# A change to a kernel

A Trainium2 kernel in raw Bass. Each change is traced through the code before it is run; then its result is given, and at the end why.

## The inputs

From the reference program:

~~~python
kernel_name = 'mk_gnn_preln_d2_gnn_r64_76b543'
~~~

The reference program's inputs, by name, type and shape:

~~~text
x: float32 [50000, 256]
src: int32 [12500]
dst: int32 [12500]
edge_attr_16: float32 [12500, 16]
edge_attr_4: float32 [12500, 4]
L0_gnn_W: float32 [256, 256]
L0_gnn_b: float32 [256]
L1_gnn_W_up0: float32 [64, 64]
L1_gnn_W_up1: float32 [64, 64]
L1_gnn_M1: float32 [16, 64]
L1_gnn_M2: float32 [64, 64]
L1_gnn_M3: float32 [64, 64]
L1_gnn_M4: float32 [64, 256]
L1_gnn_W_lin0: float32 [64, 64]
L1_gnn_W_lin1: float32 [64, 64]
L1_gnn_Wsc0: float32 [64, 64]
L1_gnn_Wsc1: float32 [64, 64]
L1_gnn_Wc0: float32 [64, 5]
L1_gnn_Wc1: float32 [64, 4]
L1_gnn_WB0: float32 [64, 64]
L1_gnn_WB1: float32 [64, 64]
L1_gnn_gamma0: float32 [64]
L1_gnn_beta0: float32 [64]
L1_gnn_gamma1: float32 [64]
~~~

## The kernel

This version passes the check below. Parts that the changes do not touch are left out, as marked.

~~~python
from contextlib import ExitStack
import concourse.bass as bass
from concourse import mybir
ALU = mybir.AluOpType
ACT = mybir.ActivationFunctionType
F32 = mybir.dt.float32
BF16 = mybir.dt.bfloat16
F16 = mybir.dt.float16
I32 = mybir.dt.int32
P = 128
N = 50000
E = 12500
D = 256
C = 64
R = 16
J = 4
NG = P * J
G = -(-N // NG)
TAIL = N - (G - 1) * NG
TAILP = TAIL // J
T = -(-E // P)
T += T % 2
S = T // 2
LASTP = E - (P - 1) * T
PAD = T - LASTP
ROW = D + 1
EDGES = P * T
EPS = 1e-5
INV3 = 3.0 ** -0.5
XS = 8
NOWHERE = 1 << 20
assert TAIL == TAILP * J and 0 < LASTP < T
class Step:
    def __init__(self, b, u, k, n, unroll, looped=False):
        self.b, self.u, self.k, self.n, self.unroll, self.looped = b, u, k, n, unroll, looped
    def at(self, d=0):
        return self.b * self.unroll + (self.u - d)
    def live(self, d=0):
        assert not self.looped or self.k >= d, "more steps have to come before the loop"
        return 0 <= self.k - d < self.n
    def slot(self, d, m):
        return (self.u - d) % m
    def uses(self, d, m):
        return self.b * (self.unroll // m) + (self.u - d) // m + 1
def run(eng, n, skew, body, first=2, unroll=4):
    hi = n // unroll - (1 if n % unroll == 0 else 0)
    for s in range(first * unroll):
        body(Step(s // unroll, s % unroll, s, n, unroll))
    with eng.Fori(first, hi, 1) as b:
        for u in range(unroll):
            body(Step(b, u, first * unroll + u, n, unroll, looped=True))
    for s in range(hi * unroll, n + skew):
        body(Step(s // unroll, s % unroll, s, n, unroll))
def run_written_out(n, skew, body):
    for s in range(n + skew):
        body(Step(s // 4, s % 4, s, n, 4))
def run_groups(eng, skew, body):
    run(eng, G, skew, body, first=1, unroll=XS)
class Signal:
    def __init__(self, sem, base=0):
        self.sem, self.base = sem, base
def done(eng, sem, s, d=0, per=1):
    if s.live(d):
        eng.wait_ge(sem.sem, s.at(d) * per + (per + sem.base))
def landed(eng, slots, s, d=0, dmas=1):
    if s.live(d):
        one = slots[s.slot(d, len(slots))]
        eng.wait_ge(one.sem, s.uses(d, len(slots)) * (16 * dmas) + one.base)
def all_landed(eng, slots, n, dmas=1):
    for i, one in enumerate(slots):
        eng.wait_ge(one.sem, 16 * dmas * len(range(i, n, len(slots))) + one.base)
def reused(slots, n, count):
    return [Signal(one.sem, one.base + 16 * len(range(i, n, len(slots)))) for i, one in enumerate(slots)][:count]
class Chain:
    def __init__(self, eng, sem, per=0, i=0, marked=0):
        self.eng, self.sem, self.base, self.per, self.k = eng, sem.sem, i * per + sem.base, per, marked
    def mark(self, instruction):
        self.k += 1
        instruction.then_inc(self.sem, 1)
    def wait(self):
        self.eng.wait_ge(self.sem, self.base + self.k)
    def __call__(self, instruction):
        self.mark(instruction)
        self.wait()
    def end(self):
        assert self.k == self.per, self.k
def build(nc, x, src, dst, ea16, ea4, W, b, Wup0, Wup1, M1, M2, M3, M4, Wlin0, Wlin1, Wsc0, Wsc1,
          Wc0, Wc1, WB0, WB1, gamma0, beta0, gamma1, out):
    with ExitStack() as ctx:
        def sb(name, shape, dt=F32):
            return ctx.enter_context(nc.sbuf_tensor(name, shape, dt))
        def sem(name):
            return ctx.enter_context(nc.semaphore(name))
        def sems(name, n):
            return [Signal(sem(f"{name}{i}")) for i in range(n)]
        def named(prefix, names):
            return {n: Signal(sem(f"{prefix}_{n}")) for n in names.split()}
        def after(signals, names):
            return {n: Signal(signals[n].sem, signals[n].base + S) for n in names.split()}
        def dram(name, shape, dt=F32):
            return nc.dram_tensor(name, shape, dt, kind="Internal").ap()
# ... lines 102 to 110 left out
        ones = sb("ones", [P, P])
# ... lines 112 to 183 left out
        sidx = sb("sidx", [P, 4, 2], I32)
        eq = sb("eq", [P, 4, 2, 2 * P])
        difference = x1b[:, 0, 0:4 * P].rearrange("p (a e) -> p a e", a=2)
        eq_junk = sb("eq_junk", [P, 2, 2 * P])
        n_later = sb("n_later", [P, 2])
        coef = sb("coef", [P, 4, 2])
        addb = sb("addb", [P, 4, 2, D])
        dot = sb("dot", [P, 2, C])
        products = sb("products", [P, 2, 3, C])
        outer = sb("outer", [P, 2, 3, C])
        tmp_a = sb("tmp_a", [P, 2, C])
        tmp_b = sb("tmp_b", [P, 2, C])
        mt, bt = (hb[:, a, 0:2, :].rearrange("p j d -> p (j d)") for a in range(2))
        asb, asq = (x1b[:, :, i * 2 * D:(i + 1) * 2 * D].rearrange("p s (a k c) -> p s a k c", a=2, k=4)
                    for i in range(2))
        vv = sb("vv", [P, 2, C])
        term = sb("term", [P, 3, 2, 2, C])
        bsb = sb("bsb", [P, 2, 2, 4, C])
        osb = sb("osb", [P, 2, 2, 2 * D])
        lead_f = sb("lead_f", [P, T])
        lead = sb("lead", [P, T])
        g_sb = sb("g_sb", [P, 2, C + 1])
        z_sb = sb("z_sb", [P, 3, C])
        row_sb = sb("row_sb", [1, 5 * C])
        slot_sum = sb("slot_sum", [P, 5 * C])
        fin = sb("fin", [P, 8, C])
        scale = sb("scale", [P, 4, C])
        centered = h2b[:, :, :, 0:C]
        bias = sb("bias", [P, C])
        bank = [ctx.enter_context(nc.psum_tensor(f"bank{i}", [P, 512], F32)) for i in range(8)]
        gram0, gram1 = bank[4][:, 0:P], bank[4][:, P:2 * P]
        spread = (bank[6], bank[1])
        o_bank = (bank[6], bank[5])
        f_o = big[:, 0:4, 0:2 * D].rearrange("p s (a d) -> p s a d", a=2)
        f_x = big[:, 0:4, 2 * D:4 * D].rearrange("p s (a d) -> p s a d", a=2)
        f_rows = [hb[:, a // 2, a % 2 * 2:a % 2 * 2 + 2, :] for a in range(4)]
        def xj(t, slot, width):
            return t[:, slot, 0:J * width].rearrange("p (j d) -> p j d", j=J)
        def by_component(rows):
            return rows.rearrange("p (c x) -> p x c", x=3)
        def groups(table):
            return (table[0:(G - 1) * NG, :].rearrange("(g p j) d -> g p (j d)", p=P, j=J),
                    table[(G - 1) * NG:N, :].rearrange("(p j) d -> p (j d)", j=J))
        x_groups, out_groups, x1_groups = groups(x), groups(out), groups(x1_tab)
        def group(table, s, d=0):
            return (table[1], TAILP) if s.k - d == G - 1 else (table[0][s.at(d)], P)
        def pair(t, s, d=0):
            return t[:, bass.ds(s.at(d) * 2, 2)]
        def rows_of(index):
            return bass.IndirectOffsetOnAxis(ap=index, axis=0)
        edge_loads, loads, mlp_loads = [], [], []
        for col, e in ((1, dst), (2, src)):
# ... lines 236 to 250 left out
            mlp_loads += [(m_sb[half.start:half.start + R, 0, half], M1), (m_sb[half, 1, half], M2),
                      (m_sb[half, 2, half], M3), (m4_sb[half, :], M4)]
        loads += [(cw[:, 0:5 * C], Wc0.rearrange("c k -> (c k)").partition_broadcast(P)),
                  (cw[:, 5 * C:9 * C], Wc1.rearrange("c k -> (c k)").partition_broadcast(P))]
        loads += [(g_b[:, i, :], w.partition_broadcast(P)) for i, w in enumerate((gamma0, beta0, gamma1))]
        LOADED, MLP_LOADED = 16 * len(loads), 16 * len(mlp_loads)
        EDGES_LOADED = 16 * len(edge_loads)
        CLEARED = 16 * (S + 2)
        pre = named("pre", "dve_chain consts edges mlp inputs prepared b3 claim_cleared cleared deg root dinv dinv_out")
        cnt = named("cnt", "rbf onehot counted turned0 act0 layer1 act1 layer2 act2 layer3 act3 layer4 weights")
        tpw_out = sems("tpw_out", 2)
        p1 = named("p1", "chain_a chain_b chain_m chain_n stats1 root1 norm1 relu1 turned ht xw x1 stats2 root2 norm2 "
                         "relu2 gram")
        x_in, x1_out, claim_out, node_in, win_in = (sems("x_in", XS), sems("x1_out", 2), sems("claim_out", 1), sems("node_in", 1),
                                                   sems("win_in", 1))
        e1 = named("e1", "own others chain_a chain_b chain_c eq sidx coef stats root norm relu turned ht xw v "
                         "merged add")
        e1_got, e1_out = sems("e1_got", 4), sems("e1_out", 1)
        e2 = named("e2", "differences chain_m weighted up gram message")
        e2 |= after(e1, "own others eq sidx stats root norm relu turned ht merged add")
        e2_got, e2_out, tp_in = sems("e2_got", 4), sems("e2_out", 1), sems("tp_in", 2)
        e3 = named("e3", "chain_p chain_l lead m_turned mt a_done a b b_turned bt o_done o summed")
        e3 |= after(e2, "stats root norm relu turned ht")
        e3_got, eo_out, ex_out, msg_got = sems("e3_got", 4), sems("eo_out", 2), sems("ex_out", 4), sems("msg_got", 4)
        fs = named("fs", "chain grams grams_end products z sums var root weights")
        p2 = named("p2", "relu0 chain_p chain_a chain_b stats root norm relu turned ht y out")
        y_in, y_out = reused(x_in, G, XS), sems("y_out", 2)
        f = named("f", "chain rows")
        f_in, f_out = reused(y_in, G, 4), sems("f_out", 4)
        for chain, per in (("chain_a", 1), ("chain_b", 1), ("chain_c", 3)):
            e2[chain] = Signal(e1[chain].sem, S * per)
            if chain != "chain_c":
                e3[chain] = Signal(e1[chain].sem, 2 * S * per)
        n_consts = []
        waited = {nc.gpsimd.engine: sem("waited_pool"), nc.tensor.engine: sem("waited_pe"),
                  nc.vector.engine: sem("waited_dve")}
        def settle(eng):
            eng.sem_inc(waited[eng.engine], 1)
        block = ctx.enter_context(nc.Block())
        @block.gpsimd
        def _(pool):
            g = nc.gpsimd
            n = [0]
            def const(instruction, wait=False):
                n[0] += 1
                instruction.then_inc(pre["consts"].sem, 1)
                if wait:
                    pool.wait_ge(pre["consts"].sem, n[0])
# ... lines 299 to 323 left out
            for t in (up_w, lin_w, sc_w, wb_w, zeros, addb):
                const(g.memset(t[:], 0.0))
            for t in (ones[:], ones_bf[:], h2b[:, :, :, 0:1], h2[:, :, :, 0:1]):
                const(g.memset(t, 1.0))
            const(g.memset(eps_col[:], EPS))
            n_consts.append(n[0])
            def rbf_step(s):
                if s.live():
                    if s.k == 0:
                        pool.wait_ge(pre["consts"].sem, n_consts[1])
                        pool.wait_ge(pre["edges"].sem, EDGES_LOADED)
                    done(pool, cnt["turned0"], s, 2)
                    settle(pool)
                    g.tensor_copy(rbf[:, s.slot(0, 2), :, 0:R],
                                  ea16_sb[:, bass.ds(s.at() * (2 * R), 2 * R)].rearrange("p (a r) -> p a r", a=2)
                                  ).then_inc(cnt["rbf"].sem, 1)
            run(pool, S, 0, rbf_step)
# ... lines 341 to 355 left out
            def winner_step(s):
                t = s.k
                pool.indirect_dma_start(winner_i[:, t:t + 1], None, claim_tab, rows_of(idx3[:, 1, t:t + 1])
                                        ).then_inc(win_in[0].sem, 16)
            all_landed(pool, claim_out, T)
            run_written_out(T, 0, winner_step)
            def gather(got_sems, s, which, table, free):
                landed(pool, got_sems, s, 4, dmas=2)
                free(s)
                for i in range(2):
                    t = 2 * s.k + i
                    pool.indirect_dma_start(xg[:, s.slot(0, 4), i, :], None, table, rows_of(idx3[:, which, t:t + 1])
                                            ).then_inc(got_sems[s.slot(0, 4)].sem, 16)
            def scatter_add(sm, out_sems, s, d, table):
                if s.live(d):
                    done(pool, sm["add"], s, d)
                    done(pool, sm["sidx"], s, d)
                    landed(pool, out_sems, s, d + 1, dmas=2)
                    for i in range(2):
                        pool.indirect_dma_start(table, rows_of(sidx[:, s.slot(d, 4), i:i + 1]),
                                                addb[:, s.slot(d, 4), i, :], None,
                                                compute_op=ALU.add).then_inc(out_sems[0].sem, 16)
            def e1_step(s):
                if s.live():
                    gather(e1_got, s, 1, x, lambda s: done(pool, e1["relu"], s, 4))
                if s.k == 4:
                    all_landed(pool, x1_out, G)
                scatter_add(e1, e1_out, s, 4, x1_tab)
# ... lines 384 to 386 left out
            def e2_step(s):
                if s.live():
                    gather(e2_got, s, 2, x1_tab, lambda s: done(pool, e2["relu"], s, 4))
                scatter_add(e2, e2_out, s, 5, msg_tab)
            pool.wait_ge(pre["cleared"].sem, CLEARED)
            run_written_out(S, 5, e2_step)
            def e3_free(s):
                done(pool, e3["relu"], s, 4)
                landed(pool, ex_out, s, 4)
            def e3_step(s):
                if s.live():
                    gather(e3_got, s, 1, x1_tab, e3_free)
# ... lines 399 to 417 left out
            def f_step(s):
                done(pool, f["rows"], s, 0)
                if s.k == 0:
                    all_landed(pool, y_out, G)
                for i in range(2):
                    t = 2 * s.k + i
                    pool.indirect_dma_start(out, rows_of(final_idx[:, t:t + 1]), f_rows[s.slot(0, 4)][:, i, :],
                                            None, bounds_check=N - 1, oob_is_err=False
                                            ).then_inc(f_out[s.slot(0, 4)].sem, 16)
            pool.wait_ge(e3["lead"].sem, 1)
            run_written_out(S, 0, f_step)
            all_landed(pool, f_out, S, dmas=2)
        @block.sync
        def _(sp):
# ... lines 432 to 442 left out
            def tpw_step(s):
                if s.live(4):
                    done(sp, cnt["weights"], s, 4)
                    sp.dma_start(tpw_tab[s.at(4)], tpb[:, s.slot(4, 2)].rearrange("p a k c -> p (a k c)")
                                 ).then_inc(tpw_out[s.slot(4, 2)].sem, 16)
                if s.live():
                    n = 2 * D
                    sp.dma_start(m[:, bass.ds(s.at() * n, n)], zeros[:, 0:n]).then_inc(pre["cleared"].sem, 16)
            run(sp, S, 4, tpw_step)
            def p1_step(s):
                if s.live():
                    done(sp, p1["x1"], s, XS, per=2)
                    rows, n = group(x_groups, s)
                    sp.dma_start(big[0:n, s.slot(0, XS), 0:J * D], rows).then_inc(x_in[s.slot(0, XS)].sem, 16)
                if s.live(4):
                    done(sp, p1["x1"], s, 4, per=2)
                    rows, n = group(x1_groups, s, 4)
                    sp.dma_start(rows, x1b[0:n, s.slot(4, 2), :]).then_inc(x1_out[s.slot(4, 2)].sem, 16)
            run_groups(sp, 4, p1_step)
            all_landed(sp, tpw_out, S)
            def tp_step(s):
                if s.live():
                    done(sp, e2["message"], s, 2)
                    sp.dma_start(tpb[:, s.slot(0, 2)].rearrange("p a k c -> p (a k c)"),
                                 tpw_tab[s.at()]).then_inc(tp_in[s.slot(0, 2)].sem, 16)
# ... lines 468 to 470 left out
            def e3_step(s):
# ... lines 472 to 479 left out
                if s.live(4):
                    done(sp, e3["o"], s, 4)
                    sp.dma_start(edge_o[s.at(4)].rearrange("p (a d) -> p a d", a=2),
                                 osb[:, s.slot(4, 2), :, D:2 * D]).then_inc(eo_out[s.slot(4, 2)].sem, 16)
            run(sp, S, 4, e3_step)
            def p2_step(s):
# ... lines 486 to 500 left out
            def f_step(s):
                if s.live():
                    a = s.slot(0, 4)
                    done(sp, f["rows"], s, 4)
                    sp.dma_start(big[:, a, 0:2 * D], edge_o[s.at()]).then_inc(f_in[a].sem, 16)
                    sp.dma_start(big[:, a, 2 * D:4 * D], edge_x[s.at()]).then_inc(f_in[a].sem, 16)
# ... lines 507 to 509 left out
        def _(pe):
# ... lines 511 to 549 left out
            def add_product(gram, n, a, b):
                half = n % 2 * C
                return mm(gram[half:half + C, 0:b.shape[-1]], a, b, start=False, stop=False)
            def turn_group(sm, s):
                done(pe, sm["relu1" if sm is p1 else "relu"], s, 2)
                if sm is p2:
                    done(pe, p2["relu0"], s, 2)
                for q in range(2):
                    if s.live(3):
                        pe.wait_ge(sm["ht"].sem, s.at(3) * 2 + q + 1)
                    for j in range(2):
                        for k in range(2):
                            last = nc.tensor.transpose(bank[q][:, (2 * j + k) * P:(2 * j + k + 1) * P],
                                                       hb[:, s.slot(2, 2), 2 * q + j, k * P:(k + 1) * P], ident[:])
                    last.then_inc(sm["turned"].sem, 1)
# ... lines 565 to 590 left out
            def spread_own(sm, s):
                done(pe, sm["own"], s, 0)
                done(pe, sm["eq"], s, 2)
                for i in range(2):
                    last = mm(spread[s.slot(0, 2)][:, i * P:(i + 1) * P],
                              own[:, s.slot(0, 2), i:i + 1].to_broadcast([P, P]), ident[:],
                              start=True, stop=True)
                last.then_inc(sm["others"].sem, 1)
            def turn(h, to, ready):
                for i in range(2):
                    for k in range(2):
                        last = nc.tensor.transpose(to[:, (2 * i + k) * P:(2 * i + k + 1) * P],
                                                   h[:, i, k * P:(k + 1) * P], ident[:])
                last.then_inc(ready.sem, 1)
            def merge(sm, s, d, rows, to):
                for i in range(2):
                    for k in range(2):
                        last = mm(to[:, i * D:(i + 1) * D], eq[:, s.slot(d, 4), k, i * P:(i + 1) * P],
                                  rows[:, k, 0:D], start=(k == 0), stop=(k == 1))
                last.then_inc(sm["merged"].sem, 1)
            def e1_step(s):
# ... lines 612 to 622 left out
                if s.live(2):
                    done(pe, e1["ht"], s, 2)
                    done(pe, e1["v"], s, 3)
                    mm(bank[2][:], ones_bf[:], b3[:], start=True, stop=False)
                    for i in range(2):
                        y = bank[2][:, i * D:(i + 1) * D]
                        for k in range(2):
                            last = mm(y, ht[:, 0, (2 * i + k) * P:(2 * i + k + 1) * P], w_sb[:, k, :],
                                      start=False, stop=(i == 1 and k == 1))
                    last.then_inc(e1["xw"].sem, 1)
            run(pe, S, 3, e1_step)
            def e2_step(s):
# ... lines 635 to 645 left out
                if s.live(2):
                    done(pe, e2["ht"], s, 2)
                    done(pe, e2["message"], s, 4)
                    for i in range(2):
                        for k in range(2):
                            last = mm(bank[2 + s.slot(2, 2)][:, i * D + k * P:i * D + (k + 1) * P],
                                      ht[:, 0, (2 * i + k) * P:(2 * i + k + 1) * P], up_w[:, k, :], start=True,
                                      stop=True)
                    last.then_inc(e2["up"].sem, 1)
                    done(pe, e2["weighted"], s, 2)
                    settle(pe)
                    for i in range(2):
                        h, w = h2[:, s.slot(2, 2), i, :], hw[:, s.slot(2, 2), i, :]
                        add_product(gram0, i, w[:, 0:C], h[:, 0:C + 1])
                        for c in range(1, 4):
                            last = add_product(gram1, i + c, w[:, c * C:(c + 1) * C], h[:, 1 + c * C:1 + (c + 1) * C])
                    last.then_inc(e2["gram"].sem, 1)
            run(pe, S, 4, e2_step)
            def e3_step(s):
                if s.live(2):
                    landed(pe, msg_got, s, 2)
                    done(pe, e3["mt"], s, 3)
                    turn(msg_in[:, s.slot(2, 4)], bank[1], e3["m_turned"])
                if s.live(2):
                    done(pe, e3["relu"], s, 2)
                    done(pe, e3["ht"], s, 3)
                    turn(h2[:, s.slot(2, 2), :, 1:ROW], bank[0], e3["turned"])
                if s.live(6):
                    done(pe, e3["o"], s, 6)
                    for i in range(2):
                        last = mm(bank[7][0:1, 0:5 * C], ones[:, 0:1], osb[:, s.slot(6, 2), i, 0:5 * C],
                                  start=(s.k == 6 and i == 0), stop=(s.k == S + 5 and i == 1))
                    last.then_inc(e3["summed"].sem, 1)
                if s.live(4):
                    done(pe, e3["b"], s, 4)
                    done(pe, e3["bt"], s, 5)
                    turn(bsb[:, s.slot(4, 2)].rearrange("p a k c -> p a (k c)"), bank[3], e3["b_turned"])
                if s.live(2):
                    done(pe, e3["mt"], s, 2)
                    done(pe, e3["a"], s, 3)
                    for i in range(2):
                        for k in range(2):
                            last = mm(bank[2][:, i * D + k * P:i * D + (k + 1) * P],
                                      mt[:, (2 * i + k) * P:(2 * i + k + 1) * P], lin_w[:, k, :], start=True, stop=True)
                    last.then_inc(e3["a_done"].sem, 1)
                if s.live(4):
                    done(pe, e3["bt"], s, 4)
                    done(pe, e3["ht"], s, 4)
                    done(pe, e3["o"], s, 6)
                    for i in range(2):
                        for k in range(2):
                            y = o_bank[s.slot(4, 2)][:, i * D + k * P:i * D + (k + 1) * P]
                            at = slice((2 * i + k) * P, (2 * i + k + 1) * P)
                            mm(y, bt[:, at], wb_w[:, k, :], start=True, stop=False)
                            last = mm(y, ht[:, s.slot(4, 4), at], sc_w[:, k, :], start=False, stop=True)
                    last.then_inc(e3["o_done"].sem, 1)
            run(pe, S, 6, e3_step)
            mm(bank[4][:, 0:2 * P], zeros[:, 0:P], zeros[:, 0:2 * P], start=False, stop=True
               ).then_inc(fs["grams_end"].sem, 1)
            pe.wait_ge(fs["grams"].sem, 1)
            for i in range(2):
                mm(bank[i][0:C, 0:C], g_sb[:, i, 1 - i:1 - i + C], sc_twice[:, i, :], start=True,
                   stop=True).then_inc(fs["products"].sem, 1)
            pe.wait_ge(fs["z"].sem, 1)
            mm(bank[2][:, 0:2 * C], ones[0:C, :], z_sb[0:C, 0:2].rearrange("p a c -> p (a c)"), start=True, stop=True)
            mm(bank[2][:, 2 * C:3 * C], ones[:], z_sb[:, 2], start=True, stop=True)
            mm(bank[3][:, 0:5 * C], ones[0:1, :], row_sb[:], start=True, stop=True).then_inc(fs["sums"].sem, 1)
            pe.wait_ge(fs["weights"].sem, 1)
            def p2_step(s):
                if s.live(2):
                    turn_group(p2, s)
                    for q in range(2):
                        if s.live(3):
                            pe.wait_ge(p2["out"].sem, s.at(3) * 2 + q + 1)
                        pe.wait_ge(p2["ht"].sem, s.at(2) * 2 + q + 1)
                        for j in range(2):
                            for k in range(2):
                                y = bank[2 + q][:, j * D + k * P:j * D + (k + 1) * P]
                                last = mm(y, ht[:, q, (2 * j + k) * P:(2 * j + k + 1) * P], fin_w[:, k, :], start=True,
                                          stop=(k == 1))
                                if k == 0:
                                    mm(y[:, 0:C], ones_bf[:], bias3[:], start=False, stop=True)
                        last.then_inc(p2["y"].sem, 1)
            run_groups(pe, 2, p2_step)
        @block.scalar
        def _(act):
            s_act = nc.scalar.activation
            act.wait_ge(pre["consts"].sem, n_consts[0])
            for to, what in mlp_loads:
                act.dma_start(to, what).then_inc(pre["mlp"].sem, 16)
            def count_step(s):
                if s.live():
                    done(act, cnt["turned0"], s, 0)
                    done(act, cnt["layer1"], s, 1)
                    nc.scalar.copy(mlp_t[:, 0, :], bank[2][:, 0:P]).then_inc(cnt["act0"].sem, 1)
                for i, from_ in ((1, bank[3]), (2, bank[6]), (3, bank[7])):
                    if s.live(i):
                        done(act, cnt[f"layer{i}"], s, i)
                        done(act, cnt[f"layer{i + 1}"], s, i + 1)
                        s_act(mlp_t[:, i, :], from_[:, 0:P], ACT.Silu).then_inc(cnt[f"act{i}"].sem, 1)
                if s.live(4):
                    done(act, cnt["layer4"], s, 4)
                    landed(act, tpw_out, s, 6)
                    for i in range(2):
                        last = nc.scalar.copy(tpb[:, s.slot(4, 2), i].rearrange("p k c -> p (k c)"),
                                              bank[4 + i][:, 0:D])
                    last.then_inc(cnt["weights"].sem, 1)
            run(act, S, 4, count_step)
            act.wait_ge(pre["consts"].sem, n_consts[1])
            act.wait_ge(pre["deg"].sem, 1)
            s_act(deg[:], deg[:], ACT.Sqrt).then_inc(pre["root"].sem, 1)
            act.wait_ge(pre["dinv"].sem, 1)
            act.dma_start(node_tab.rearrange("(g p j) a -> p g (j a)", p=P, j=J),
                          of_node[:].rearrange("p (g j) a -> p g (j a)", j=J)).then_inc(pre["dinv_out"].sem, 16)
            def root(sm, which, k, a, n, s, d=0):
                done(act, sm[f"stats{which}"], s, d)
                s_act(sd[:, k, a, 0:n], mv[:, k, a, 0:n, 1], ACT.Sqrt, bias=eps_col[:]
                      ).then_inc(sm[f"root{which}"].sem, 1)
            def p1_step(s):
                def relu1(j):
                    a = s.slot(1, 2)
                    return s_act(hb[:, a, j, :], xj(big, s.slot(1, XS), D)[:, j, :], ACT.Relu,
                                 bias=rs[:, 0, a, 1, j:j + 1], scale=rs[:, 0, a, 0, j:j + 1])
                def relu2(d, j):
                    a = s.slot(d, 2)
                    return s_act(h2b[:, a, j, 1:ROW], xj(x1b, a, D)[:, j, :], ACT.Relu,
                                 bias=rs[:, 1, a, 2, j:j + 1], scale=rs[:, 1, a, 1, j:j + 1])
                if s.live(2):
                    for q in range(2):
                        act.wait_ge(p1["turned"].sem, s.at(2) * 2 + q + 1)
                        if s.live(3):
                            act.wait_ge(p1["xw"].sem, s.at(3) * 2 + q + 1)
                        nc.scalar.copy(ht[:, q, :], bank[q][:]).then_inc(p1["ht"].sem, 1)
                if s.live(4):
                    relu2(4, 2)
# ... lines 781 to 799 left out
            def relu_by_component(h, rows, r, j):
                s_act(h[:, 0:C], rows[:, 0:C], ACT.Relu, bias=r[:, 1, j:j + 1], scale=r[:, 0, j:j + 1])
                return relu_vectors(h, rows, r, j)
            def relu_vectors(h, rows, r, j):
                return s_act(by_component_out(h[:, C:D]), by_component(rows[:, C:D]), ACT.Relu,
                             bias=r[:, 1, j:j + 1], scale=r[:, 0, j:j + 1])
            def by_component_out(h):
                return h.rearrange("p (x c) -> p x c", x=3)
            def merged_rows(sm, out_sems, s, d, merged):
                done(act, sm["merged"], s, d)
                landed(act, out_sems, s, d + 4, dmas=2)
                nc.scalar.copy(addb[:, s.slot(d, 4), :, 0:D], merged[:].rearrange("p (a d) -> p a d", a=2)
                               ).then_inc(sm["add"].sem, 1)
            def e1_step(s):
                if s.live(3):
# ... lines 815 to 818 left out
                    for i in range(2):
                        last = s_act(vb[:, a, i, :], bank[2][:, i * D:(i + 1) * D], ACT.Identity,
                                     scale=coef[:, s.slot(3, 4), i:i + 1])
                    last.then_inc(e1["v"].sem, 1)
                if s.live(2):
                    done(act, e1["turned"], s, 2)
                    done(act, e1["xw"], s, 3)
                    nc.scalar.copy(ht[:, 0, :], bank[0][:]).then_inc(e1["ht"].sem, 1)
                if s.live(1):
                    a = s.slot(1, 2)
                    done(act, e1["norm"], s, 1)
                    done(act, e1["turned"], s, 3)
                    for i in range(2):
                        last = s_act(hg[:, a, i, :], xg[:, s.slot(1, 4), i, 0:D], ACT.Relu,
                                     bias=rs[:, 0, a, 1, i:i + 1], scale=rs[:, 0, a, 0, i:i + 1])
                    last.then_inc(e1["relu"].sem, 1)
                if s.live():
# ... lines 836 to 839 left out
            def e2_step(s):
                if s.live(2):
                    done(act, e2["turned"], s, 2)
                    done(act, e2["up"], s, 3)
                    nc.scalar.copy(ht[:, 0, :], bank[0][:]).then_inc(e2["ht"].sem, 1)
                if s.live(1):
                    a = s.slot(1, 2)
# ... lines 847 to 853 left out
                if s.live(1):
# ... lines 855 to 858 left out
                    for i in range(2):
                        last = s_act(difference[:, i, :], spread[s.slot(1, 2)][:, 0:2 * P], ACT.Square,
                                     bias=own[:, s.slot(1, 2), 2 + i:3 + i])
                    last.then_inc(e2["differences"].sem, 1)
                if s.live(1):
                    done(act, e2["relu"], s, 1)
                    for i in range(2):
                        last = s_act(hw[:, a, i, :], h2[:, a, i, 1:ROW], ACT.Identity,
                                     scale=node_edge[:, bass.ds(s.at(1) * 2 + i, 1), 1, 1])
                    last.then_inc(e2["weighted"].sem, 1)
                    done(act, e2["differences"], s, 1)
                    s_act(eq[:, s.slot(1, 4)], difference, ACT.Relu, bias=ones[:, 0:1], scale=-1.0
                          ).then_inc(e2["eq"].sem, 1)
                if s.live(4):
                    merged_rows(e2, e2_out, s, 4, bank[7])
            run(act, S, 4, e2_step)
            def e3_step(s):
                if s.live(3):
                    a = s.slot(3, 2)
                    done(act, e3["a_done"], s, 3)
                    done(act, e3["b"], s, 5)
                    nc.scalar.copy(asb[:, a].rearrange("p a k c -> p (a k c)"), bank[2][:])
                    s_act(asq[:, a].rearrange("p a k c -> p (a k c)"), bank[2][:], ACT.Square).then_inc(e3["a"].sem, 1)
                if s.live(2):
                    done(act, e3["m_turned"], s, 2)
                    done(act, e3["a_done"], s, 3)
                    nc.scalar.copy(mt, bank[1][:]).then_inc(e3["mt"].sem, 1)
                if s.live(2):
                    done(act, e3["turned"], s, 2)
                    done(act, e3["o_done"], s, 6)
                    nc.scalar.copy(ht[:, s.slot(2, 4), :], bank[0][:]).then_inc(e3["ht"].sem, 1)
                if s.live(4):
                    done(act, e3["b_turned"], s, 4)
                    done(act, e3["o_done"], s, 5)
                    nc.scalar.copy(bt, bank[3][:]).then_inc(e3["bt"].sem, 1)
                if s.live(5):
                    a = s.slot(5, 2)
                    done(act, e3["o_done"], s, 5)
                    done(act, e3["summed"], s, 7)
                    landed(act, eo_out, s, 7)
                    for i in range(2):
                        o = o_bank[a][:, i * D:(i + 1) * D]
                        leads = lead[:, bass.ds(s.at(5) * 2 + i, 1)]
                        s_act(osb[:, a, i, 0:D], o, ACT.Square, scale=leads)
                        last = s_act(osb[:, a, i, D:2 * D], o, ACT.Identity, scale=leads)
                    last.then_inc(e3["o"].sem, 1)
                if s.live(1):
                    a = s.slot(1, 2)
                    done(act, e3["norm"], s, 1)
                    done(act, e3["turned"], s, 3)
                    for i in range(2):
                        last = relu_by_component(h2[:, a, i, 1:ROW], xg[:, s.slot(1, 4), i, :], rs[:, 0, a], i)
                    last.then_inc(e3["relu"].sem, 1)
                if s.live():
                    root(e3, "", 0, s.slot(0, 2), 2, s)
            run(act, S, 5, e3_step)
            for i in range(2):
                act.wait_ge(fs["var"].sem, i + 1)
                s_act(fin[:, 6 + i, :], fin[:, 4 + i, :], ACT.Sqrt, bias=eps_col[:]).then_inc(fs["root"].sem, 1)
            def p2_step(s):
                a = s.slot(1, 2)
                if s.live(1):
                    done(act, p2["norm"], s, 1)
                    done(act, p2["turned"], s, 3, per=2)
                for q in range(2):
                    if s.live(1):
                        relu_vectors(hb[:, a, q, :], xj(big, s.slot(1, XS), D)[:, q, :], rs[:, 0, a], q)
                    if s.live(2):
                        act.wait_ge(p2["turned"].sem, s.at(2) * 2 + q + 1)
                        if s.live(3):
                            act.wait_ge(p2["y"].sem, s.at(3) * 2 + q + 1)
                        nc.scalar.copy(ht[:, q, :], bank[q][:]).then_inc(p2["ht"].sem, 1)
                if s.live():
                    root(p2, "", 0, s.slot(0, 2), J, s)
# ... lines 933 to 938 left out
        def _(dve):
# ... lines 940 to 954 left out
            def from_trash(delta, index, end):
                for i in range(2):
                    last = v.tensor_scalar(delta[:].rearrange("p (s a) -> p a s", a=2)[:, i],
                                           index[:].rearrange("p (s a) -> p a s", a=2)[:, i],
                                           trash[:, end, i:i + 1], None, ALU.subtract)
                return last
# ... lines 961 to 971 left out
            def three_parts(chain, f, bf, to):
                chain(v.tensor_copy(bf[:, 0, :], f[:, 0, :]))
                chain(v.tensor_tensor(f[:, 1, :], f[:, 0, :], bf[:, 0, :], ALU.subtract))
                chain(v.tensor_copy(bf[:, 1, :], f[:, 1, :]))
                chain(v.tensor_tensor(f[:, 2, :], f[:, 1, :], bf[:, 1, :], ALU.subtract))
                chain(v.tensor_copy(bf[:, 2, :], f[:, 2, :]))
                chain(v.tensor_scalar(to, bf[:, 0, :], ident[0:3, 0:1], None, ALU.mult))
                chain(v.scalar_tensor_tensor(out=to, in0=bf[:, 1, :], scalar=ident[0:3, 1:2], in1=to,
                                             op0=ALU.mult, op1=ALU.add))
                return v.scalar_tensor_tensor(out=to, in0=bf[:, 2, :], scalar=ident[0:3, 2:3], in1=to,
                                              op0=ALU.mult, op1=ALU.add)
            def onehot_step(s):
                if s.live():
                    done(dve, cnt["counted"], s, 2)
                    for i in range(2):
                        for which, lo, hi in ((0, lo_d, hi_d), (1, lo_s, hi_s)):
                            o = onehot[:, s.slot(0, 2), i, which, :]
                            v.tensor_scalar(o[:, 0:P], iota_h[:, 0:P], lo[:, bass.ds(s.at() * 2 + i, 1)], None,
                                            ALU.is_equal)
                            last = v.tensor_scalar(o[:, P:P + G * J], iota_h[:], hi[:, bass.ds(s.at() * 2 + i, 1)],
                                                   None, ALU.is_equal)
                    last.then_inc(cnt["onehot"].sem, 1)
# ... lines 994 to 1019 left out
            def moments(sm, chain, k, rows, s, d=0):
                one = Chain(dve, sm[chain], 1, s.at(d))
                for j, row in enumerate(rows):
                    last = v.bn_stats(st[:, k, j, :], row)
                one.mark(last)
                return one
            def mean_variance(sm, one, signal, k, a, n):
                one.wait()
                settle(dve)
                for j in range(n):
                    last = v.bn_aggr(mv[:, k, a, j, :], st[:, k, j, :])
                last.then_inc(sm[signal].sem, 1)
                one.end()
            def one_over(sm, a, n, s, d):
                one = Chain(dve, sm["chain_b"], 1, s.at(d))
                done(dve, sm["root1" if sm is p1 else "root"], s, d)
                one.mark(v.reciprocal(rs[:, 0, a, 0, 0:n], sd[:, 0, a, 0:n]))
                return one
            def minus_mean(sm, one, a, n):
                one.wait()
                v.scalar_tensor_tensor(out=rs[:, 0, a, 1, 0:n], in0=mv[:, 0, a, 0:n, 0], scalar=-1.0,
                                       in1=rs[:, 0, a, 0, 0:n], op0=ALU.mult, op1=ALU.mult
                                       ).then_inc(sm["norm1" if sm is p1 else "norm"].sem, 1)
                one.end()
            def p1_step(s):
                def own_moments(js):
                    for j in js:
                        last = v.bn_stats(st[:, 0, j, :], xj(big, s.slot(0, XS), D)[:, j, :])
                    return last
# ... lines 1049 to 1101 left out
            def same_index(sm, s, d):
                done(dve, sm["others"], s, d)
                done(dve, sm["merged"], s, d + 4)
                for i in range(2):
                    last = v.tensor_scalar(eq[:, s.slot(d, 4), i, :], spread[s.slot(d, 2)][:, 0:2 * P],
                                           own[:, s.slot(d, 2), i:i + 1], None, ALU.is_equal)
                last.then_inc(sm["eq"].sem, 1)
            def count_later(sm, s, d):
                one = Chain(dve, sm["chain_c"], 3, s.at(d))
                done(dve, sm["eq"], s, d)
                for i in range(2):
                    last = v.tensor_tensor_reduce(out=eq_junk[:, i, :], in0=eq[:, s.slot(d, 4), i, :],
                                                  in1=later[:, i, :], scale=1.0, scalar=0.0, op0=ALU.mult,
                                                  op1=ALU.add, accum_out=n_later[:, i:i + 1])
                one.mark(last)
                return one
            def find_last(one, s, d):
                one.wait()
                one.mark(v.scalar_tensor_tensor(out=pair(last_in_pair, s, d), in0=n_later[:], scalar=0.0,
                                                in1=pair(valid, s, d), op0=ALU.is_equal, op1=ALU.mult))
            def offset(one, s, d, delta):
                one.wait()
                one.mark(v.tensor_tensor(sidx_f[:], pair(last_in_pair, s, d), pair(delta, s, d), ALU.mult))
            def scatter_to(sm, one, out_sems, s, d, end):
                one.wait()
                landed(dve, out_sems, s, d + 4, dmas=2)
                v.tensor_tensor(sidx[:, s.slot(d, 4), :], sidx_f[:], trash[:, end, :], ALU.add).then_inc(sm["sidx"].sem, 1)
                one.end()
            def edge_moments(sm, got_sems, s, dmas):
                landed(dve, got_sems, s, 0, dmas=dmas)
                return moments(sm, "chain_a", 0, [xg[:, s.slot(0, 4), i, 0:D] for i in range(2)], s)
            def take_own(sm, s, index):
                done(dve, sm["others"], s, 2)
                if sm is e2:
                    done(dve, e2["differences"], s, 2)
                    v.tensor_scalar(own[:, s.slot(0, 2), 2:4], pair(index, s), -1.0, None, ALU.mult)
                v.tensor_copy(own[:, s.slot(0, 2), 0:2], pair(index, s)).then_inc(sm["own"].sem, 1)
                done(dve, sm["own"], s, 0)
            dve.wait_ge(node_in[0].sem, 16 * 2 * T)
# ... lines 1141 to 1148 left out
            one(v.tensor_scalar(final_idx[:], lead_f[:], float(NOWHERE), None, ALU.add))
            v.tensor_scalar(lead_f[:], lead[:], 1.0, None, ALU.mult).then_inc(e3["lead"].sem, 1)
            def e1_step(s):
                if s.live():
# ... lines 1153 to 1162 left out
                if s.live(1):
                    last_ones = count_later(e1, s, 1)
                    done(dve, e1["v"], s, 5)
                    c = pair(node_edge, s, 1)
                    v.tensor_tensor(coef[:, s.slot(1, 4), :], c[:, :, 0, 0], c[:, :, 1, 0], ALU.mult
                                    ).then_inc(e1["coef"].sem, 1)
# ... lines 1169 to 1172 left out
            def e2_step(s):
# ... lines 1174 to 1178 left out
                if message:
# ... lines 1180 to 1184 left out
                    m = msg_in[:, s.slot(3, 4), :, 0:D].rearrange("p a (k c) -> p a k c", k=4)
                    s1 = pair(ea4_sb, s, 3)[:, :, 1:4].unsqueeze(3).to_broadcast([P, 2, 3, C])
                    s0 = [ea4_sb[:, bass.ds(s.at(3) * 2 + i, 1), 0] for i in range(2)]
                    one.mark(v.tensor_tensor(products[:], up[:, :, 1:4, :], s1, ALU.mult))
                if s.live(1):
# ... lines 1190 to 1218 left out
                    for i in range(2):
                        last = v.scalar_tensor_tensor(out=m[:, i, 0, :], in0=up[:, i, 0, :], scalar=s0[i],
                                                      in1=w[:, i, 0, :], op0=ALU.mult, op1=ALU.mult)
                    one.mark(last)
                    v.tensor_tensor(m[:, :, 1:4, :], m[:, :, 1:4, :], outer[:], ALU.add)
                    one.wait()
                    v.scalar_tensor_tensor(out=m[:, :, 0, :], in0=tmp_b[:], scalar=INV3, in1=m[:, :, 0, :],
                                           op0=ALU.mult, op1=ALU.add).then_inc(e2["message"].sem, 1)
                    one.end()
            run(dve, S, 3, e2_step)
            def coefficients(i):
                return poly[:, i].unsqueeze(1).to_broadcast([P, 2, 2, C])
            def both(t):
                return t.unsqueeze(2).to_broadcast([P, 2, 2, C])
            def e3_step(s):
                if s.live(1):
                    norm = one_over(e3, s.slot(1, 2), 2, s, 1)
                if s.live():
                    sums = edge_moments(e3, e3_got, s, 2)
                if s.live(1):
                    minus_mean(e3, norm, s.slot(1, 2), 2)
                if s.live():
                    mean_variance(e3, sums, "stats", 0, s.slot(0, 2), 2)
                if s.live(3):
                    a = s.slot(3, 2)
                    one = Chain(dve, e3["chain_p"], 6, s.at(3))
                    done(dve, e3["a"], s, 3)
                    done(dve, e3["b_turned"], s, 5)
                    A, Q, B = asb[:, a], asq[:, a], bsb[:, a]
                    one.mark(v.tensor_tensor(vv[:], Q[:, :, 1, :], Q[:, :, 2, :], ALU.add))
                if s.live(3):
                    v.tensor_tensor(term[:, 0], coefficients(1), both(A[:, :, 0, :]), ALU.mult)
                    one.wait()
                    one.mark(v.tensor_tensor(vv[:], vv[:], Q[:, :, 3, :], ALU.add))
                if s.live(3):
                    v.tensor_tensor(term[:, 1], coefficients(2), both(Q[:, :, 0, :]), ALU.mult)
                if s.live(3):
                    one.wait()
                    one.mark(v.tensor_tensor(term[:, 2], coefficients(3), both(vv[:]), ALU.mult))
                    v.tensor_tensor(tmp_a[:], poly_vv[:].to_broadcast([P, 2, C]), vv[:], ALU.mult)
                    v.tensor_tensor(term[:, 0], term[:, 0], coefficients(0), ALU.add)
                    one.wait()
                    one.mark(v.tensor_tensor(term[:, 1], term[:, 1], term[:, 2], ALU.add))
# ... lines 1262 to 1271 left out
            dve.wait_ge(fs["grams_end"].sem, 1)
            dve.wait_ge(e3["summed"].sem, S)
            v.tensor_copy(g_sb[:, 0, :], gram0[:, 0:C + 1])
            v.tensor_copy(row_sb[:], bank[7][0:1, 0:5 * C])
# ... lines 1276 to 1295 left out
            one(v.reciprocal(fin[:, 6:8, :], fin[:, 6:8, :]))
            v.tensor_tensor(scale[:, 0, :], fin[:, 6, :], g_b[:, 0, :], ALU.mult)
            for k in range(1, 4):
                last = v.tensor_tensor(scale[:, k, :], fin[:, 7, :], g_b[:, 2, :], ALU.mult)
            one(last)
            one(v.tensor_tensor(bias[:], fin[:, 0, :], scale[:, 0, :], ALU.mult))
            v.tensor_tensor(fin_w[:].rearrange("p a c -> p (a c)"), sc_w[:].rearrange("p a c -> p (a c)"),
                            scale[:].rearrange("p a c -> p (a c)"), ALU.mult)
            one(v.tensor_tensor(bias[:], g_b[:, 1, :], bias[:], ALU.subtract))
            one(v.tensor_copy(bias_f[:, 0, :], bias[0:3, :]))
# ... lines 1306 to 1313 left out
                def add_scalars(q):
                    dve.wait_ge(p2["y"].sem, s.at(2) * 2 + q + 1)
                    y = bank[2 + q][:].rearrange("p (j d) -> p j d", j=2)
                    v.tensor_tensor(o[:, 2 * q:2 * q + 2, 0:C], y[:, :, 0:C], x1[:, 2 * q:2 * q + 2, 0:C], ALU.add)
                def add_vectors(q):
                    y = bank[2 + q][:].rearrange("p (j d) -> p j d", j=2)
                    v.tensor_tensor(o[:, 2 * q:2 * q + 2, C:D].rearrange("p j (c x) -> p j c x", x=3),
                                    y[:, :, C:D].rearrange("p j (x c) -> p j c x", x=3),
                                    x1[:, 2 * q:2 * q + 2, C:D].rearrange("p j (c x) -> p j c x", x=3), ALU.add
                                    ).then_inc(p2["out"].sem, 1)
# ... lines 1324 to 1355 left out
_INS = ["x", "src", "dst", "edge_attr_16", "edge_attr_4", "L0_gnn_W", "L0_gnn_b", "L1_gnn_W_up0", "L1_gnn_W_up1",
# ... lines 1357 to 1359 left out
def kernel(**inputs):
# ... lines 1361 to 1366 left out
    for name in _INS:
        a = _np.ascontiguousarray(inputs[name])
        arrays[f"in_{name}_dram"] = a
        args.append(nc.dram_tensor(f"in_{name}_dram", a.shape, _mybir.dt.from_np(a.dtype), kind="ExternalInput").ap())
    args.append(nc.dram_tensor("out_0_dram", (N, D), _mybir.dt.float32, kind="ExternalOutput").ap())
# ... lines 1372 to 1375 left out
~~~

## The check

Each version is built for the chip and then run in the instruction-level simulator with its race detector on. The run must end, and the outputs must be finite and agree with the reference within bounds. A version can fail by a data race, a semaphore race, a deadlock, NaN or inf, wrong values, a read of memory that it has not written, or a refusal by the build. The simulator fills memory that was never written with NaN and refuses most reads of bytes that still belong to an earlier tile.

## Change 1, to the kernel above

~~~diff
--- before.py
+++ after.py
@@ -672,8 +672,10 @@
                     turn(h2[:, s.slot(2, 2), :, 1:ROW], bank[0], e3["turned"])
                 if s.live(6):
                     done(pe, e3["o"], s, 6)
-                    for i in range(2):
-                        last = mm(bank[7][0:1, 0:5 * C], ones[:, 0:1], osb[:, s.slot(6, 2), i, 0:5 * C],
+                    settle(pe)
+                    for i in range(2):
+                        last = mm(bank[7][0:1, 0:5 * C], lead[:, bass.ds(s.at(6) * 2 + i, 1)],
+                                  osb[:, s.slot(6, 2), i, 0:5 * C],
                                   start=(s.k == 6 and i == 0), stop=(s.k == S + 5 and i == 1))
                     last.then_inc(e3["summed"].sem, 1)
                 if s.live(4):
@@ -699,6 +701,7 @@
                             mm(y, bt[:, at], wb_w[:, k, :], start=True, stop=False)
                             last = mm(y, ht[:, s.slot(4, 4), at], sc_w[:, k, :], start=False, stop=True)
                     last.then_inc(e3["o_done"].sem, 1)
+            pe.wait_ge(e3["lead"].sem, 1)
             run(pe, S, 6, e3_step)
             mm(bank[4][:, 0:2 * P], zeros[:, 0:P], zeros[:, 0:2 * P], start=False, stop=True
                ).then_inc(fs["grams_end"].sem, 1)
@@ -896,12 +899,9 @@
                     done(act, e3["o_done"], s, 5)
                     done(act, e3["summed"], s, 7)
                     landed(act, eo_out, s, 7)
-                    for i in range(2):
-                        o = o_bank[a][:, i * D:(i + 1) * D]
-                        leads = lead[:, bass.ds(s.at(5) * 2 + i, 1)]
-                        s_act(osb[:, a, i, 0:D], o, ACT.Square, scale=leads)
-                        last = s_act(osb[:, a, i, D:2 * D], o, ACT.Identity, scale=leads)
-                    last.then_inc(e3["o"].sem, 1)
+                    o = o_bank[a][:].rearrange("p (i d) -> p i d", i=2)
+                    s_act(osb[:, a, :, 0:D], o, ACT.Square)
+                    nc.scalar.copy(osb[:, a, :, D:2 * D], o).then_inc(e3["o"].sem, 1)
                 if s.live(1):
                     a = s.slot(1, 2)
                     done(act, e3["norm"], s, 1)
~~~

### Trace

1. The diff, in order.
   - PE `e3_step`, `s.live(6)`: adds `settle(pe)` (semaphore `waited_pe`). The stationary operand of the sum goes from `ones[:, 0:1]` to `lead[:, bass.ds(s.at(6) * 2 + i, 1)]`. Output stays `bank[7][0:1, 0:320]`, moving operand stays `osb`.
   - Before PE's e3 run: adds `pe.wait_ge(e3["lead"].sem, 1)`.
   - ACT `e3_step`, `s.live(5)`: four activations scaled by `lead` become one `Square` and one `copy` over both halves of `o_bank[a]`. `e3["o"]` is incremented by the copy.

2. Shapes and legality of the PE operand. E = 12500 gives T = 98 and S = 49. `lead` is `sb("lead", [P, T])`, fp32, and `osb` is fp32, so the operand dtypes match. The slice is [128, 1], contraction 128, one output row, 320 columns, which is 1280 bytes of a 2 KiB bank. The output starts at partition 0 as before. The stationary operand comes from SBUF, which the PE can read. The offset is a run-time value inside the Fori; a start address in a register is a form the Trainium skill's SBUF page mentions, and 4-byte steps keep it aligned. That no printed PE line has such an offset leaves a small doubt about the builder, not a fault.

3. Index range by hand. First live step is k = 6: b = 1, u = 2, at(6) = 4 + 2 - 6 = 0, columns 0 and 1. At k = 8, the first looped step, b = 2 and u = 0: 8 - 6 = 2, columns 4 and 5. A middle step, b = 6 and u = 3: 24 - 3 = 21, columns 42 and 43. The last is k = 54: at(6) = 48, columns 96 and 97, inside T = 98. On the ACT side, step k handled at(5) into slot (u - 5) % 2. PE reads slot (u - 6) % 2 one step later, which is the same edge pair and the same half of `osb`. So the weight column matches the rows.

4. Who writes `lead` before PE reads it? DVE issues `v.tensor_scalar(lead_f[:], lead[:], 1.0, None, ALU.mult).then_inc(e3["lead"].sem, 1)` ahead of its `e1_step`. That instruction reads `lead`, so the earlier writes of `lead` have to be ordered before it. The lines that compute `lead` are left out, but the visible neighbour runs through `one(...)`, which marks and waits. PE's new wait for 1 orders every later PE read of `lead` after that increment. No printed later line rewrites `lead`.

5. Could the new wait block, or be met by another increment? `lead` is named freshly in `named("e3", ...)`, is not remapped by `after(...)`, and has one printed increment. Pool already waits for the same value before its `f_step`. DVE reaches the increment before its e1 loop, while PE waits only after finishing its e2 run, and that run itself needed DVE's e2 work. The value is therefore already 1 on arrival, and there is no cycle.

6. `settle(pe)` adds one increment per live step, 49 in all, on `waited_pe`. No printed line waits on that semaphore, so no wait can be confused. Its neighbours are `done(pe, e3["o"], s, 6)` before and the matmul after. The sequencer increment claims nothing about completion and nothing relies on it.
   LDWEIGHTS may be pulled ahead of in-flight matmuls by the Trainium skill's TensorE page. Here the weights are `lead`, settled since long before, while `osb` is the moving operand guarded by `e3["o"]`.

7. Accumulation in bank 7: `start=(s.k == 6 and i == 0)` fires in the unrolled prologue (k = 0..7). All looped steps carry False, and `stop` fires at k = 54, i = 1. Unchanged. Both column groups 0:256 and 256:320 are covered by the first matmul, so the second accumulates on written columns.

8. ACT shapes. `o_bank[a][:]` is [128, 512], viewed as [128, 2, 256]. `osb[:, a, :, 0:D]` is [128, 2, 256] at row step 512, and `osb[:, a, :, D:2 * D]` is the same shape. The half index i maps to columns i*256..i*256+255, as the removed slice did. PSUM read and SBUF write are legal for ACT. The last PSUM element is 511, inside the bank.

9. ACT ordering. The waits `o_done` (5), `summed` (7) and `landed(act, eo_out, s, 7)` all remain above the new instructions.
   Is the Square's output covered by the copy's increment? The removed code hung one increment on the last of four activations; now it is the last of two. ACT is a strict FIFO in the skill, and both pass down one pipe with equal element counts, so the Square precedes the signalled copy. PE reads 0:320, covering Square's 0:256 and copy's 256:320. SP stores D:2D after the same semaphore. At k = 7, slot (7-5)%2 = 0 is overwritten after `summed` for the k-7 = 0 item, which is the previous user of slot 0. Closed.

10. Are the sums the same? Before: sum of (lead*o)^2 and of lead*o. Now: sum of lead*o^2 and of lead*o. These agree exactly when lead is 0 or 1. The definition is left out. The winner table picks one edge per node, and the use in `final_idx` as a mask onto `NOWHERE` fits a 0/1 flag. A pad row with finite o contributes 0 in both versions, and a NaN would have survived the scale by 0 before as well.

11. What of `edge_o`, which now holds unscaled o? SP stores `osb[..., D:2 * D]` to `edge_o` and later loads it into `big[:, a, 0:2 * D]`, the `f_o` rows. Those become `f_rows`, scattered with `rows_of(final_idx[:, t:t + 1])`, `bounds_check=N - 1, oob_is_err=False`. `final_idx` is `lead_f + NOWHERE` with NOWHERE = 1048576, far above N = 50000, so a non-lead row falls outside and is dropped. A lead row had scale 1, so its value is unchanged. The DVE arithmetic of `f_step` is left out, but it acts per row and non-lead rows do not reach `out`.

12. Could the unscaled rows bring inf? Every o was already produced finite in PSUM in the passing version, for 0 times inf would have given NaN in the sums. Squares of such values are of the same kind as those of lead rows.

13. Weighing. The riskiest new access is PE's read of `lead` at a run-time column; `pe.wait_ge(e3["lead"].sem, 1)` closes its order and step 3 its range. The largest semantic move, unmasked rows in `edge_o`, is closed by the bounds check on `final_idx`. What is left is the unseen definition of `lead` and the builder's acceptance of the run-time stationary operand. The forecast is a pass.

Verdict before the run: it passes the check (chance of passing: 86 in 100).

### Result

The version was refused by the build.

~~~text
AssertionError: a register-held lhsT / LDWEIGHTS address is not supported with float32 operands
  line 509, in build: @block.tensor
  line 705, in _: run(pe, S, 6, e3_step)
  line 51, in run: body(Step(b, u, first * unroll + u, n, unroll, looped=True))
  line 677, in e3_step: last = mm(bank[7][0:1, 0:5 * C], lead[:, bass.ds(s.at(6) * 2 + i, 1)],
~~~

## Trying a fix

The message refuses a float32 lhsT whose start address is held in a register. The change made `lead[:, bass.ds(s.at(6) * 2 + i, 1)]` the stationary operand. `lead` is float32, and inside `Fori` the `b` in `s.at(6)` is a loop register. The written-out steps 0 to 7 have integer columns, so step 6 and step 7 built; the traceback ends in the `looped=True` body, whose first step is 8. Step 2 called this a small doubt about the builder, but it is the fault.

The repair has to supply the same two weights at an address fixed at build time. ACT already handles the pair one step earlier and signals `e3["o"]`, so it can copy them into a double-buffered tile under the guards of `osb`. No other printed float32 lhsT has a register-held start.

~~~diff
--- before.py
+++ after.py
@@ -211,4 +211,5 @@
         centered = h2b[:, :, :, 0:C]
         bias = sb("bias", [P, C])
+        lead_now = sb("lead_now", [P, 2, 2])
         bank = [ctx.enter_context(nc.psum_tensor(f"bank{i}", [P, 512], F32)) for i in range(8)]
         gram0, gram1 = bank[4][:, 0:P], bank[4][:, P:2 * P]
@@ -675,5 +676,5 @@
                     settle(pe)
                     for i in range(2):
-                        last = mm(bank[7][0:1, 0:5 * C], lead[:, bass.ds(s.at(6) * 2 + i, 1)],
+                        last = mm(bank[7][0:1, 0:5 * C], lead_now[:, s.slot(6, 2), i:i + 1],
                                   osb[:, s.slot(6, 2), i, 0:5 * C],
                                   start=(s.k == 6 and i == 0), stop=(s.k == S + 5 and i == 1))
@@ -901,4 +902,5 @@
                     landed(act, eo_out, s, 7)
                     o = o_bank[a][:].rearrange("p (i d) -> p i d", i=2)
+                    nc.scalar.copy(lead_now[:, a, :], pair(lead, s, 5))
                     s_act(osb[:, a, :, 0:D], o, ACT.Square)
                     nc.scalar.copy(osb[:, a, :, D:2 * D], o).then_inc(e3["o"].sem, 1)
~~~

`s.slot(6, 2)` depends only on `u`, an integer, so the lhsT address is static. The small copy precedes the signalled copy on ACT, and `e3["o"]` covers it as it covers the Square. The wait on `summed` two steps back guards reuse of the slot. ACT read `lead` at this place before the change. New risks are 16 bytes per partition, a register-held ACT input, and the unseen definition of `lead`; a pass is likely. Chance of passing: 87 in 100.

The patched version passed the check.

The run confirms the cause and the three edits together: with `lead_now` read at a build-time column, the version builds and passes; it was not run on a chip. The patch cures the fault and keeps the weighting on PE, at the price of one more ACT copy per step. `pe.wait_ge(e3["lead"].sem, 1)` could go, since PE no longer reads `lead`.

## Why change 1 failed

The build's own message supplies the deciding rule, which concerns a float32 stationary operand and not every operand. Before the change, `ones[:, 0:1]` stood there at a fixed address, and the run-time index sat on the ACT scale. The other printed PE products take fixed buffers or choose them with `s.slot(...)`, which takes from the step only `u` and so stays a Python integer inside the loop.

On a chip. The build refuses this version, so no program exists and nothing reaches a chip.

The trace in hindsight. The forecast before the run was wrong. Step 2 reached the right operand and noted that "no printed PE line has such an offset", then set this down as "a small doubt about the builder, not a fault". It took a register-held start, which the Trainium skill's SBUF page mentions under alignment, as good for a float32 stationary operand too.

The printed code pointed further. `own`, `eq`, `w`, `h2` and `msg_in` reach PE through `s.slot`, and `ht` through `s.slot` or a Python integer, while run-time offsets such as `bass.ds(s.at(1) * 2 + i, 1)` stand on ACT, DVE, Pool or DMA operands. Comparing the role and dtype of the new operand with those uses would have raised the risk well above what was given.

Step 3 computed the columns correctly but treated the looped step k = 8 only as a range question, although it is where the address stops being a constant. The patched version keeps that run-time index on an ACT input, which the build accepted.

To carry over. When a change moves a loop-indexed slice into the stationary operand of a float32 matmul, check whether the index is a Python integer or a loop register in the looped body; the builder's message here refuses the register form.
